# A change to a kernel

A Trainium2 kernel in raw Bass. Each change is traced through the code before it is run; then its result is given, and at the end why.

## The inputs

From the reference program:

~~~python
kernel_name = 'mk_decoder_postln_d4_seqx_r8_9a095b'
~~~

The reference program's inputs, by name, type and shape:

~~~text
x: float32 [16, 128, 128]
ctx_1024: float32 [16, 128, 128]
mask_BxSxS2_ik1: int32 [16, 128, 128]
mask_BxS2_if1: int32 [16, 128]
L0_attn_W_ih: float32 [80, 128]
L0_attn_W_hh: float32 [80, 20]
L0_attn_b_ih: float32 [80]
L0_attn_b_hh: float32 [80]
L0_attn_W_mu: float32 [3, 20]
L0_attn_b_mu: float32 [3]
L0_attn_W_sig: float32 [1, 20]
L0_attn_b_sig: float32 [1]
L0_xattn_Wq: float32 [128, 128]
L0_xattn_bq: float32 [128]
L0_xattn_Wk: float32 [128, 128]
L0_xattn_bk: float32 [128]
L0_xattn_Wv: float32 [128, 128]
L0_xattn_bv: float32 [128]
L0_xattn_Wo: float32 [128, 128]
L0_xattn_bo: float32 [128]
L0_ffn_g_info: float32 [12, 2, 128]
L0_ffn_W_qkv: float32 [128, 384]
L0_ffn_W_proj: float32 [128, 128]
L0_ffn_b_proj: float32 [128]
L1_attn_Wqkv: float32 [384, 128]
L1_attn_bqkv: float32 [384]
L1_attn_Wout: float32 [128, 128]
L1_attn_bout: float32 [128]
L1_attn_gamma: float32 [128]
L1_attn_beta: float32 [128]
L1_xattn_Wq: float32 [128, 128]
L1_xattn_bq: float32 [128]
L1_xattn_Wk: float32 [128, 128]
L1_xattn_bk: float32 [128]
L1_xattn_Wv: float32 [128, 128]
L1_xattn_bv: float32 [128]
L1_ffn_ln1_g: float32 [128]
L1_ffn_ln1_b: float32 [128]
L1_ffn_w1: float32 [512, 128]
L1_ffn_b1: float32 [512]
L1_ffn_ln2_g: float32 [512]
L1_ffn_ln2_b: float32 [512]
L1_ffn_w2: float32 [128, 512]
L1_ffn_b2: float32 [128]
L2_attn_q_w1: float32 [128, 512]
L2_attn_q_b1: float32 [512]
L2_attn_q_w2: float32 [512, 128]
L2_attn_q_b2: float32 [128]
L2_attn_k_w1: float32 [128, 512]
L2_attn_k_b1: float32 [512]
L2_attn_k_w2: float32 [512, 128]
L2_attn_k_b2: float32 [128]
L2_attn_v_w1: float32 [128, 512]
L2_attn_v_b1: float32 [512]
L2_attn_v_w2: float32 [512, 128]
L2_attn_v_b2: float32 [128]
L2_attn_proj_w: float32 [128, 128]
L2_attn_proj_b: float32 [128]
L2_xattn_Wq: float32 [128, 128]
L2_xattn_bq: float32 [128]
L2_xattn_Wk: float32 [128, 128]
L2_xattn_bk: float32 [128]
L2_xattn_Wv: float32 [128, 128]
L2_xattn_bv: float32 [128]
L2_xattn_Wo: float32 [128, 128]
L2_xattn_bo: float32 [128]
L2_ffn_ln1_g: float32 [128]
L2_ffn_ln1_b: float32 [128]
L2_ffn_w1: float32 [512, 128]
L2_ffn_b1: float32 [512]
L2_ffn_ln2_g: float32 [512]
L2_ffn_ln2_b: float32 [512]
L2_ffn_w2: float32 [128, 512]
L2_ffn_b2: float32 [128]
L3_attn_Wq: float32 [128, 128]
L3_attn_bq: float32 [128]
L3_attn_Wk: float32 [128, 8]
L3_attn_bk: float32 [8]
L3_attn_Wv: float32 [128, 8]
L3_attn_bv: float32 [8]
L3_attn_Wo: float32 [128, 128]
L3_attn_bo: float32 [128]
L3_xattn_ln_m_g: float32 [128]
L3_xattn_ln_m_b: float32 [128]
L3_xattn_ln_l_g: float32 [128]
L3_xattn_ln_l_b: float32 [128]
L3_xattn_Wq: float32 [128, 1024]
L3_xattn_Wkv: float32 [128, 2048]
L3_xattn_Wout: float32 [1024, 128]
L3_ffn_Wg: float32 [8, 128]
L3_ffn_W1: float32 [8, 512, 128]
L3_ffn_b1: float32 [8, 512]
L3_ffn_Wo: float32 [128, 256]
L3_ffn_bo: float32 [128]
~~~

## The kernel

This version passes the check below. Parts that the changes do not touch are left out, as marked.

~~~python
import math
from contextlib import ExitStack
import numpy as np
import concourse.bass as bass
from concourse import mybir
F32 = mybir.dt.float32
BF16 = mybir.dt.bfloat16
I32 = mybir.dt.int32
ACT = mybir.ActivationFunctionType
ALU = mybir.AluOpType
AXX = mybir.AxisListType.X
BATCH, TOK, DIM, HEADS = 16, 128, 128, 16
HD = DIM // HEADS
# ... lines 14 to 16 left out
LSTM_H, REG = 20, 5
FF = 512
EXPERTS, XH, XD = 8, 16, 64
# ... lines 20 to 22 left out
REG_ROWS = HEADS * REG
# ... lines 24 to 28 left out
class Columns:
    def __init__(self, *sizes):
        self.at, end = {}, 0
# ... lines 32 to 35 left out
    def __call__(self, name, of=0, width=None):
        a, n = self.at[name]
        return slice(a + of, a + (n if width is None else of + width))
# ... lines 39 to 54 left out
CONST = Columns(("ident", 128), ("rel", 128), ("tri", 128), ("triT", 128), ("causal", 128),
                ("cos", 128), ("sin", 128), ("headmask", HEADS), ("tilemask", 4), ("foldmask", 4), ("blockmask", 128),
                ("regsel", 128), ("notreg", 1), ("regscale", 1), ("minushalf", 16),
                ("step", 128), ("earlier", 64), ("seqmask", BATCH), ("second", 1))
VAUG = slice(0, 512)
ARENA = 11200
ATT = Columns(("kept", 512), ("x", 128), ("c", 128), ("xcT", 128), ("qT", 128), ("kT", 128),
              ("wide", 512), ("P", 2048), ("PT", 2048), ("O", 128), ("OnT", 128), ("r", 128),
              ("m", 16), ("rec", 16), ("stats", 8), ("mv", 4), ("rstd", 1), ("m2", 4),
              ("regq", REG_ROWS))
# ... lines 65 to 69 left out
MLP_TOK = MLP_SEQS * TOK
MLP = Columns(("kept", 512), ("xT", 2 * MLP_TOK), ("G", 6 * FF))
assert MLP.size <= QKV_KEPT
LAT = Columns(("n", 256), ("nT", 256), ("qT", 1024), ("kT", 2048),
              ("V", 2 * XH * XD), ("P", 2048), ("PT", 2048), ("O", 1024), ("r", 128),
              ("m", 16), ("rec", 16), ("stats", 16), ("mv", 4), ("rstd", 4))
MOE = Columns(("sig", 768), ("t", 1024), ("acc", 512), ("accT", 512), ("base", 256), ("r", 256), ("stats", 12), ("mv", 4),
              ("rstd", 2))
MOE_AT = LAT.at["kT"][0]
assert MOE_AT + MOE.size <= LAT.at["PT"][0]
FF1 = Columns(("xn", 128), ("xnT", 128), ("u", FF), ("uT", FF), ("xb", 128), ("r", 128), ("stats", 18), ("mv", 6),
              ("rstd", 3))
assert QKV_KEPT + FF1.size <= ARENA
FF2 = Columns(("h", 128), ("hbT", 64), ("u", FF), ("n", FF), ("nbT", FF // 2), ("xb", 128), ("r", 128), ("stats", 18),
              ("mv", 6), ("rstd", 3), ("peak", 2), ("unit", 2), ("scale", 2), ("back", 2))
assert QKV_KEPT + FF2.size <= ARENA
LIN = Columns(("xT", 128), ("e", 256), ("f", 256), ("wide", 512), ("PT", 1024), ("OT", 512), ("O", 128), ("OnT", 128),
              ("rec", 16), ("xb", 128), ("yg", 128), ("r", 128), ("stats", 12), ("mv", 4), ("rstd", 2))
LIN_AT = QKV_KEPT + 1344
assert LIN_AT + LIN.size <= ARENA
for c in (ATT, MLP, LAT):
    assert c.size <= ARENA
def decoder(nc, x_tok, x_T, ctx_tok, ctx_T, mask, mask_row, w_early, w_late, w_last, w_rest, bias, cols, rows,
            const, out, last=S_MOE):
    ctx = ExitStack()
    with ctx:
        def sb(name, shape, dt=F32):
            return ctx.enter_context(nc.sbuf_tensor(name, shape, dt))
        def sem(name):
            return ctx.enter_context(nc.semaphore(name))
        x_all = sb("x_all", [128, BATCH, DIM])
        xT_all = sb("xT_all", [128, BATCH, TOK])
        ctx_all = xT_all
        ctxT_all = sb("ctxT_all", [128, BATCH, TOK])
        maskadd = sb("maskadd", [128, BATCH, TOK], BF16)
        WA = sb("WA", [128, max(W_EARLY.size, W_LATE.size)])
        WB = sb("WB", [128, W_REST.size])
        bias3 = sb("bias3", [128, 128 * BIAS_COLS], BF16)
        minus_round = sb("minus_round", [128, 1])
        plus_round = sb("plus_round", [128, 1])
        half_b = sb("half_b", [128, 128], BF16)
        R = sb("R", [128, ROWS.size])
        C = sb("C", [128, CONST.size])
        arena = [sb(f"arena{s}", [128, ARENA]) for s in range(2)]
        ident_b = sb("ident_b", [128, 128], BF16)
        causal_b = sb("causal_b", [128, 128], BF16)
        ones_b = sb("ones_b", [128, 128], BF16)
        negrow_b = sb("negrow_b", [128, REG_ROWS], BF16)
        tern_up = sb("tern_up", [128, FF], BF16)
        tern_down = sb("tern_down", [128, 4, DIM], BF16)
        small = sb("small", [128, 112])
        bcols = sb("bcols", [128, COLS.size])
        gates = sb("gates", [LSTM_H, 5, BATCH])
        prod = sb("prod", [LSTM_H, 2, BATCH])
        hid = [sb(f"hid{k}", [128, BATCH]) for k in range(2)]
        mu_cols = sb("mu_cols", [128, 4, BATCH])
        m_cols = [sb(f"m_cols{s}", [128, 128], BF16) for s in range(2)]
        m_rows = [sb(f"m_rows{s}", [128, 128], BF16) for s in range(2)]
        pick_b = sb("pick_b", [128, 4, 128], BF16)
        comb = sb("comb", [128, BATCH, EXPERTS])
        comb_sum = sb("comb_sum", [128, BATCH])
        mrow = sb("mrow", [128, BATCH, TOK], BF16)
        ps = [[ctx.enter_context(nc.psum_tensor(f"ps{s}_{k}", [128, 512], F32)) for k in range(4)]
              for s in range(2)]
        ident = C[:, CONST("ident")]
        def cst(name):
            return C[:, CONST(name)]
        def heads(ap, h=4):
            return ap.rearrange("p (h k) -> p h k", h=h)
        first_in = sem("first_in")
        bias_rows = sem("bias_rows")
        loaded = sem("loaded")
        bias_in = sem("bias_in")
        mask_in = sem("mask_in")
        late_in = sem("late_in")
        rest_in = sem("rest_in")
        stored = sem("stored")
        seq_done = sem("seq_done")
        const_b = sem("const_b")
        bias_cut = sem("bias_cut")
        rows_zero = sem("rows_zero")
        w_sum = sem("w_sum")
        w_mean = sem("w_mean")
        w_tern = sem("w_tern")
        gates_sum = sem("gates_sum")
        gates_tanh = sem("gates_tanh")
        cell_new = sem("cell_new")
        cell_tanh = sem("cell_tanh")
        hid_new = sem("hid_new")
        musig_sum = sem("musig_sum")
        scan_exp = sem("scan_exp")
        scan_out = sem("scan_out")
        scan_ps = sem("scan_ps")
        scan_cols = sem("scan_cols")
        pos_sq = sem("pos_sq")
        pos_w = sem("pos_w")
        pos_masked = sem("pos_masked")
        pos_T = sem("pos_T")
        pos_T_sb = sem("pos_T_sb")
        staged = sem("staged")
        xT_ps = sem("xT_ps")
        xT_sb = sem("xT_sb")
        y_ps = sem("y_ps")
        var_ok = sem("var_ok")
        rstd_ok = sem("rstd_ok")
        qkv_ps = sem("qkv_ps")
        qk_sb = sem("qk_sb")
        v_sb = sem("v_sb")
        s_ps = sem("s_ps")
        pT_sb = sem("pT_sb")
        oT_ps = sem("oT_ps")
        oT_sb = sem("oT_sb")
        o_ps = sem("o_ps")
        o_sb = sem("o_sb")
        on_ps = sem("on_ps")
        on_sb = sem("on_sb")
        q_wide = sem("q_wide")
        m_cut = sem("m_cut")
        mT_ps = sem("mT_ps")
        mT_sb = sem("mT_sb")
        sT_ps = sem("sT_ps")
        y_read = sem("y_read")
        sim_q = sem("sim_q")
        sim_mid = sem("sim_mid")
        sim_rows = sem("sim_rows")
        reg_ps = sem("reg_ps")
        reg_m = sem("reg_m")
        reg_e = sem("reg_e")
# ... lines 198 to 291 left out
        def v_(s, cols, name, of=0, width=None):
            return arena[s][:, cols(name, of, width)]
        def add_bias(out_ap, name, of=0, width=None, stop=True):
            return nc.tensor.matmul(out_ap, ones_b[:, :], bias3[:, BIAS(name, of, width)],
# ... lines 296 to 305 left out
        def rstd(pool, wait_sem, done_sem, run, i, s, cols, n=1, d=0):
            pool.wait_ge(wait_sem, nth(run, i, s + d))
            nc.gpsimd.tensor_tensor(v_(s, cols, "rstd", 0, n), v_(s, cols, "mv", 1, 2 * n - 1)[:, ::2] if n > 1
                                    else v_(s, cols, "mv", 1, 1),
                                    cst("minushalf")[:, 0:n], ALU.pow).then_inc(done_sem, 1)
# ... lines 311 to 317 left out
        def norm(dve, s, cols, dst, src, at=0):
            return nc.vector.tensor_scalar(dst, src, v_(s, cols, "mv", 2 * at, 1),
                                           v_(s, cols, "rstd", at, 1), ALU.subtract, ALU.mult)
        def norm_affine(dve, s, cols, dst, src, gamma, beta, at=0):
# ... lines 322 to 352 left out
        ORDER = (1, 2, 3, 0)
        BIASED = (1, 3)
        WIDE_Q, OT, TURN = 0, 512, 1280
        T_ORDER = (2, 0, 3, 1)
# ... lines 357 to 403 left out
        def satt_pool(pool, sub, kind):
            st = st_run[sub]
            def wides(n):
# ... lines 407 to 416 left out
                nc.gpsimd.tensor_tensor(heads(v_(n % 2, ATT, "P", WIDE_Q, 512)),
                                        src.unsqueeze(1).broadcast_to([128, 4, 128]),
                                        cst("tilemask").unsqueeze(2).broadcast_to([128, 4, 128]),
                                        ALU.mult).then_inc(q_wide, 1)
            def finish(n):
                pool.wait_ge(var_ok, of_run(tail_run[sub], n))
                nc.gpsimd.tensor_tensor(v_(n % 2, ATT, "rstd"), v_(n % 2, ATT, "mv", 1, 1), cst("minushalf")[:, 0:1],
                                        ALU.pow).then_inc(rstd_ok, 1)
            def side(n):
                nc.gpsimd.tensor_scalar(side_of(n), side_T[:, 1, :], cst("seqmask")[:, n:n + 1], None,
# ... lines 427 to 444 left out
        def satt_pe(pe, sub, kind, W, name, bias_name, mask_kind, out_w=384, out_name=None):
            out_name = out_name or name
            a, st = att_run[sub], st_run[sub]
            def rows(t):
                return slice(32 * t, 32 * t + 32)
            def keys_of(n):
                return kept_of(sub, n, 1) if kind == "kept" else v_(n % 2, ATT, "kT")
            def entered(n):
                if sub == S_X0:
                    pe.wait_ge(var_ok, of_run(tail_run[S_LSTM], BATCH - 2 + n))
                elif sub == S_X2 and n == 1:
                    pe.wait_ge(y_read, of_run(st_run[S_SELF2], BATCH - 2))
                elif sub == S_MQA and n == 0:
# ... lines 458 to 465 left out
            def front_qk(n):
# ... lines 467 to 473 left out
                for m, (w, of, src) in enumerate(parts):
                    o = ps[n % 2][1][:, 128 * m:128 * m + 128]
                    nc.tensor.matmul(o, W[:, name_cols(w, of, 128)], src, start=True, stop=False,
                                     skip_group_check=True)
                    mm = nc.tensor.matmul(o, bias3[:, BIAS(w, of, 128)], ones_b[:, :], start=False, stop=True,
                                          skip_group_check=True)
                mm.then_inc(qkv_ps, 1)
            def front_v(n):
                if kind == "kept":
                    return
                o = v_part(sub, n)
                nc.tensor.matmul(o, ctxT_all[:, n, :] if kind == "cross" else v_(n % 2, ATT, "xcT"),
                                 W[:, name_cols(name, 256, 128)], start=True, stop=False, skip_group_check=True)
                add_bias(o, bias_name, 256, 128).then_inc(qkv_ps, 1)
            def scores(n):
                z = n % 2
                pe.wait_ge(q_wide, of_run(st, n))
                if kind == "kept":
                    pe.wait_ge(kept_sb, kept_count(sub, n, 1))
                    if n == 1:
                        pe.wait_ge(kept_sb, kept_count(sub, BATCH - 1, 2))
                else:
                    pe.wait_ge(v_sb, of_run(a, n))
                if sub == S_REG:
                    pe.wait_ge(reg_Tsb, n + 1)
                if n == 0:
                    if sub == S_REG:
                        pe.wait_ge(kept_sb, kept_count(S_REG, 4, 2))
                        pe.wait_ge(y_read, of_run(st_run[S_X0], BATCH - 1))
                    if sub == S_X2:
                        pe.wait_ge(y_read, of_run(st_run[S_SELF2], BATCH - 1))
                elif n == 1:
                    if sub == S_MQA:
                        pe.wait_ge(f_var, LIN_STEPS + F1_STEPS + f2_count(BATCH + F2_R - 1))
                if n > 1:
                    pe.wait_ge(o_sb, of_run(a, n - 2))
                if n > 2:
                    pe.wait_ge(y_read, of_run(st, n - 3))
                for j in range(4):
                    for t in ORDER:
                        mm = nc.tensor.matmul(ps[z][t][:, 128 * j:128 * j + 128],
                                              v_(z, ATT, "P", WIDE_Q + 128 * j, 128)[rows(t), :],
                                              keys_of(n)[rows(t), :], start=j == 0,
                                              stop=mask_kind is None, skip_group_check=True)
                        if mask_kind is None and j == 3:
                            mm.then_inc(s_ps, 1)
                if mask_kind == "sides":
                    pe.wait_ge(side_ok, n + 1)
                    for t in ORDER:
                        nc.tensor.matmul(heads(ps[z][t][:, :]), side_T[rows(t), 0, :],
                                         side_of(n)[rows(t), :].unsqueeze(1).broadcast_to([32, 4, 128]), start=False,
                                         stop=True, skip_group_check=True).then_inc(s_ps, 1)
                elif mask_kind is not None:
                    for t in ORDER:
                        r = (maskadd[:, n:n + 1, :].broadcast_to([128, 4, 128])
                             if mask_kind == "full" else causal_b[:, :].unsqueeze(1).broadcast_to([128, 4, 128]))
                        nc.tensor.matmul(heads(ps[z][t][:, :]), ident_b[:, :], r, start=False, stop=True,
                                         skip_group_check=True).then_inc(s_ps, 1)
            def maxima_T(n):
                pe.wait_ge(m_cut, of_run(st, n))
                if sub == S_REG and n == 0:
                    pe.wait_ge(kept_sb, kept_count(S_REG, BATCH - 1, 2))
                nc.tensor.matmul(ps[(n + 1) % 2][2][:, 0:128], m_cols[n % 2][:, :], ident_b[:, :], start=True,
                                 stop=True, skip_group_check=True).then_inc(mT_ps, 1)
            def scores_T(n):
                s = n % 2
                for t in T_ORDER:
                    nc.tensor.matmul(ps[s][t][:, :], keys_of(n)[rows(t), :], v_(s, ATT, "P", WIDE_Q, 512)[rows(t), :],
                                     start=True, stop=False, skip_group_check=True)
                if mask_kind == "sides":
                    for t in T_ORDER:
                        nc.tensor.matmul(heads(ps[s][t][:, :]), side_of(n)[rows(t), :],
                                         side_T[rows(t), 0, :].unsqueeze(1).broadcast_to([32, 4, 128]), start=False,
# ... lines 547 to 556 stand in the diff
                for j in range(4):
                    for t in banks:
                        mm = nc.tensor.matmul(ps[s][t][:, 128 * j:128 * j + 128], pick_b[rows(t), j, :],
                                              m_rows[s][rows(t), :], start=False, stop=True, skip_group_check=True)
                        if j == 3:
                            mm.then_inc(sT_ps, 1)
            def values(n, banks):
                s = n % 2
                va = own_heads(s)
                for t in banks:
                    if t == T_ORDER[0]:
                        pe.wait_ge(v_sb, of_run(a, n))
                    pe.wait_ge(pT_sb, of_run(a, n, GROUPS, T_ORDER.index(t) + 1))
                    for j in range(4):
                        mm = nc.tensor.matmul(ps[s][2][PAD * j:PAD * (j + 1), t * 128:(t + 1) * 128],
                                              va[:, 4 * t + j, :], v_(s, ATT, "PT", 128 * (4 * t + j), 128),
                                              start=True, stop=True, skip_group_check=True)
                if banks == T_ORDER[2:]:
                    mm.then_inc(oT_ps, 1)
            def heads_T(n):
                s = n % 2
                pe.wait_ge(oT_sb, of_run(a, n))
                for t in range(GROUPS):
                    mm = nc.tensor.transpose(ps[s][3][:, t * 128:(t + 1) * 128],
                                             v_(s, ATT, "P", OT + 128 * t, 128), ident)
                mm.then_inc(o_ps, 1)
            def turned(n):
                pe.wait_ge(o_sb, of_run(a, n))
                to = ps[(n + 1) % 2][0][:, 256:384]
                if sub != S_REG:
                    nc.tensor.transpose(to, v_(n % 2, ATT, "O"), ident).then_inc(on_ps, 1)
                    return
                pe.wait_ge(reg_om, n + 1)
                nc.tensor.matmul(to, v_(n % 2, ATT, "O"), ident, start=True, stop=False, skip_group_check=True)
                nc.tensor.matmul(to, reg_(n, "wide")[0:REG_ROWS, :], cst("regsel")[0:REG_ROWS, :], start=False, stop=True,
                                 skip_group_check=True).then_inc(on_ps, 1)
            def output(n):
                pe.wait_ge(on_sb, of_run(a, n))
                y = ps[(n + 1) % 2][0][:, 384:512]
                nc.tensor.matmul(y, v_(n % 2, ATT, "OnT"), W[:, name_cols(out_name, out_w, 128)], start=True, stop=False,
                                 skip_group_check=True)
                mm = add_bias(y, bias_name, 384, 128) if bias_name else add_bias(y, "reg_out" if sub == S_REG else "self2_out")
                mm.then_inc(y_ps, 1)
            def reg_scores(n):
                pe.wait_ge(side_ok, n + 1)
                pe.wait_ge(reg_q, n // 4 + 1)
                bank = ps[n % 2][1][0:REG_ROWS, 0:128]
                nc.tensor.matmul(bank, reg_rows[:, REG_ROWS * n:REG_ROWS * n + REG_ROWS], keys_of(n), start=True, stop=False,
                                 skip_group_check=True)
                return nc.tensor.matmul(bank, negrow_b[0:32, :], side_of(n)[0:32, :], start=False, stop=True,
                                        skip_group_check=True)
            def reg_keep(k):
# ... lines 609 to 611 left out
                elif k == -1:
# ... lines 613 to 615 left out
            def reg_turn(n):
                pe.wait_ge(reg_e, n + 1)
                nc.tensor.transpose(ps[n % 2][1][:, 128:128 + REG_ROWS], reg_(n, "x")[0:REG_ROWS, :],
                                    ident[0:REG_ROWS, 0:REG_ROWS]).then_inc(reg_T, 1)
            def reg_values(n):
                pe.wait_ge(v_sb, of_run(a, n))
                return nc.tensor.matmul(ps[(n - 1) % 2][1][0:REG_ROWS, 256:384], reg_(n, "c", REG_ROWS),
                                        own_heads(n % 2)[:, :, 0:HD], start=True, stop=True, skip_group_check=True)
            early = T_ORDER if sub == S_MQA else T_ORDER[:2]
            for k in att_steps():
# ... lines 626 to 638 left out
                if has(k):
                    if len(early) < GROUPS:
                        fold_T(k, T_ORDER[2:])
                    values(k, T_ORDER[:2])
# ... lines 643 to 648 left out
                if has(k):
                    values(k, T_ORDER[2:])
# ... lines 651 to 671 left out
        def satt_act(act, sub, kind):
            a, st = att_run[sub], st_run[sub]
            for k in att_steps():
# ... lines 675 to 678 left out
                if sub == S_REG and has(k + 1):
                    act.wait_ge(reg_T, k + 2)
                    nc.scalar.copy(reg_(k + 1, "c", REG_ROWS), ps[(k + 1) % 2][1][:, 128:128 + REG_ROWS]).then_inc(reg_Tsb, 1)
                if has(k):
                    for m, t in enumerate(T_ORDER):
# ... lines 684 to 715 left out
                if sub == S_REG and has(n):
                    act.wait_ge(reg_m, n + 1)
                    nc.scalar.activation(reg_(n, "x")[0:REG_ROWS, :], ps[n % 2][1][0:REG_ROWS, 0:128], ACT.Exp,
                                         bias=reg_(n, "m2", 1)[0:REG_ROWS, :], scale=SCALE,
                                         accum_out=v_(s, ATT, "m2", 1, 1)[0:REG_ROWS, :]).then_inc(reg_e, 1)
# ... lines 721 to 727 left out
        def satt_dve(dve, sub, kind):
            a, st = att_run[sub], st_run[sub]
            def rope(n):
# ... lines 731 to 733 left out
                for dst, at, table in ((qk, 0, "cos"), (turn, 256, "sin")):
                    nc.vector.tensor_tensor(heads(dst, 2), heads(ps[z][1][:, at:at + 256], 2),
                                            cst(table).unsqueeze(1).broadcast_to([128, 2, 128]), ALU.mult)
                dve.drain()
                nc.vector.tensor_tensor(qk, qk, turn, ALU.add).then_inc(qk_sb, 1)
            def maxima(n, of, to):
                z = n % 2
                for m in range(of, to):
                    t = ORDER[m]
                    dve.wait_ge(s_ps, of_run(a, n, GROUPS, m + 1))
                    nc.vector.tensor_reduce(v_(z, ATT, "m", 4 * t, 4), heads(ps[z][t][:, :]), AXX, ALU.max)
            def cut_up(n):
                m = heads(v_(n % 2, ATT, "m"))
# ... lines 747 to 751 left out
            def divided(n):
# ... lines 753 to 758 left out
                to, each = v_(z, ATT, "O").rearrange("p (h d) -> p h d", d=HD), rec.unsqueeze(2).broadcast_to([128, HEADS, HD])
                if sub == S_REG:
                    nc.vector.scalar_tensor_tensor(to, o[:, :, 0:HD], cst("regscale"), each, ALU.mult,
                                                   ALU.mult).then_inc(o_sb, 1)
                    return
                nc.vector.tensor_tensor(to, o[:, :, 0:HD], each, ALU.mult).then_inc(o_sb, 1)
# ... lines 765 to 775 left out
            def reg_masked(n):
                m2 = v_(n % 2, ATT, "m2")
                nc.vector.reciprocal(m2[0:REG_ROWS, 3:4], m2[0:REG_ROWS, 1:2])
                dve.drain()
                nc.vector.scalar_tensor_tensor(reg_(n, "wide")[0:REG_ROWS, :], ps[(n - 1) % 2][1][0:REG_ROWS, 256:384],
                                               m2[0:REG_ROWS, 3:4], cst("blockmask")[0:REG_ROWS, :], ALU.mult,
                                               ALU.mult).then_inc(reg_om, 1)
            def reg_max(n):
                m2 = v_(n % 2, ATT, "m2")
                nc.vector.tensor_reduce(m2[0:REG_ROWS, 2:3], ps[n % 2][1][0:REG_ROWS, 0:128], AXX, ALU.max)
                dve.drain()
                nc.vector.tensor_scalar(m2[0:REG_ROWS, 0:1], m2[0:REG_ROWS, 2:3], -SCALE, None, ALU.mult).then_inc(reg_m, 1)
# ... lines 788 to 800 left out
                if has(k - 2):
                    normed(k - 2)
                if has(k + 1):
                    maxima(k + 1, 2, 4)
                    cut_up(k + 1)
                if sub == S_REG and k + 1 < BATCH:
                    dve.wait_ge(reg_ps, k + 3)
                    if has(k + 1):
                        reg_masked(k + 1)
                    if has(k + 2):
                        reg_max(k + 2)
        xt_run = {S_X0: 0, S_X1: 1, S_X2: 2, S_MQA: 3, S_LAT: 4}
        staged_run = {S_LSTM: 0, S_X1: 1}
        att_run = {S_X0: 0, S_REG: 1, S_SELF2: 2, S_X2: 3, S_MQA: 4}
        qkv_run = {S_X0: 0, S_X2: 1, S_MQA: 2}
        qk_run = {S_X0: 0, S_X2: 1, S_MQA: 2}
        st_run = {S_X0: 0, S_REG: 1, S_SELF2: 2, S_X2: 3, S_MQA: 4}
        kept_run = {S_REG: 0, S_SELF2: 1}
        mid_run = {S_LSTM: 0, S_LAT: 1}
        tail_run = {S_LSTM: 0, S_X0: 1, S_REG: 2, S_X1: 3, S_SELF2: 4, S_X2: 5,
                    S_MQA: 6, S_LAT: 7, S_MOE: 8}
        def name_cols(name, of=0, width=None):
            c = W_EARLY if name in W_EARLY.at else W_REST if name in W_REST.at else W_LATE
            return c(name, of, width)
        def loads(sp):
            sp.dma_start(bias_cols[:, :], bias).then_inc(bias_in, 16)
            sp.dma_start(WA[:, 0:164], w_early[:, 0:164]).then_inc(first_in, 16)
            sp.dma_start(C[:, :], const).then_inc(first_in, 16)
            sp.dma_start(xT_all[:, :, :], x_T).then_inc(first_in, 16)
            sp.wait_ge(bias_cut, 1)
            sp.wait_ge(rows_zero, 1)
            for k in range(3):
                sp.dma_start(bias3[k:k + 1, 0:LSTM_BIAS], bias_parts[0:LSTM_ROWS, k, :]).then_inc(bias_rows, 16)
            sp.dma_start(R[:, :], rows).then_inc(loaded, 16)
            sp.dma_start(WA[:, W_EARLY("ff1_up", 0, 2 * FF)], w_early[:, W_EARLY("ff1_up", 0, 2 * FF)]).then_inc(loaded, 16)
            sp.dma_start(WB[:, :], w_rest).then_inc(loaded, 16)
            sp.dma_start(x_all[:, :, :], x_tok).then_inc(loaded, 16)
            sp.dma_start(bcols[:, :], cols).then_inc(rest_in, 16)
            sp.dma_start(arena[1][:, 0:2048].bitcast(I32), mask).then_inc(mask_in, 16)
            sp.dma_start(arena[1][0:1, 2048:4096].bitcast(I32), mask_row).then_inc(mask_in, 16)
            sp.wait_ge(rows_zero, 2)
            for k in range(3):
                sp.dma_start(bias3[k:k + 1, LSTM_BIAS:], bias_parts[LSTM_ROWS:128, k, :]).then_inc(rest_in, 16)
            sp.dma_start(ctxT_all[:, :, :], ctx_T).then_inc(rest_in, 16)
            a, b = 164, W_EARLY.at["ff1_up"][0]
            sp.dma_start(WA[:, a:b], w_early[:, a:b]).then_inc(rest_in, 16)
            a = W_EARLY.at["mlp_up"][0]
            sp.dma_start(WA[:, a:W_EARLY.size], w_early[:, a:]).then_inc(rest_in, 16)
        loads_first, loads_early, loads_rest = 3, 4, 7
        LSTM_BIAS = LSTM_ROWS * BIAS_COLS
        ABS_FROM, MEAN_AT, MEAN_FROM = 16, 25, 26
        TERN = (("ff1_up", 0), ("ff1_down", 1), ("ff2_up", 2), ("ff2_down", 3))
        def W_of(name, of=0, width=None):
            return (WA if name in W_EARLY.at or name in W_LATE.at else WB)[:, name_cols(name, of, width)]
        SUMS = (0, 96)
        def abs_act(act, n):
            if n == 0:
                act.wait_ge(loaded, 16 * loads_early)
            (name, k), half = TERN[n // 2], n % 2
            nc.scalar.activation(abs_out[:, 256 * half:256 * half + 256], W_of(name, 256 * half, 256), ACT.Abs,
                                 accum_out=small[:, SUMS[half] + k:SUMS[half] + k + 1])
            act.drain()
            act.sem_inc(w_sum, 1)
        def mean_pe(pe):
            pe.wait_ge(w_sum, 2 * len(TERN))
            for half, at in enumerate(SUMS):
                mm = nc.tensor.matmul(ps[1][1][:, 0:4], ones_f[:, :], small[:, at:at + 4], start=half == 0, stop=half == 1)
            mm.then_inc(w_mean, 1)
        def start_dve(dve):
            nc.vector.memset(ones_f[:, :], 1.0)
            nc.vector.memset(ones_b[:, :], 1.0)
            for k in range(2):
                nc.vector.memset(hid[k][:, :], 0.0)
            nc.vector.memset(gates[:, :, :], 0.0)
            nc.vector.memset(half_b[:, :], 0.5)
            nc.vector.memset(minus_round[:, :], -ROUND)
            nc.vector.memset(plus_round[:, :], ROUND)
            for s in range(2):
                nc.vector.memset(m_cols[s][:, :], 0.0)
            dve.wait_ge(bias_in, 16)
            hi, mid, lo = (bias_parts[:, k, :] for k in range(3))
            b = bias_cols[:, :]
            nc.vector.tensor_copy(hi, b)
            dve.drain()
            nc.vector.tensor_tensor(b, b, hi, ALU.subtract)
            dve.drain()
            nc.vector.tensor_copy(mid, b)
            dve.drain()
            nc.vector.tensor_tensor(lo, b, mid, ALU.subtract).then_inc(bias_cut, 1)
            dve.wait_ge(first_in, 16 * loads_first)
            nc.vector.tensor_copy(ident_b[:, :], ident)
            nc.vector.tensor_copy(causal_b[:, :], cst("causal"))
            nc.vector.tensor_copy(pick_b[:, :, :], cst("foldmask").unsqueeze(2).broadcast_to([128, 4, 128]))
            nc.vector.tensor_copy(negrow_b[:, :], cst("second").broadcast_to([128, REG_ROWS]))
            ih, hh, ms = W_of("ih"), W_of("hh"), W_of("musig")
            nc.vector.tensor_scalar(ih[:, 0:60], ih[:, 0:60], 0.5, None, ALU.mult)
            nc.vector.tensor_scalar(hh[:, 0:60], hh[:, 0:60], 0.25, None, ALU.mult)
            nc.vector.tensor_scalar(hh[:, 60:80], hh[:, 60:80], 0.5, None, ALU.mult)
            nc.vector.tensor_scalar(ms, ms, 0.5, None, ALU.mult)
            dve.drain()
            dve.sem_inc(const_b, 1)
        def mean_dve(dve, n):
            mean, inv, back = small[:, 4:8], small[:, 8:12], small[:, 12:16]
            if n == 0:
                g = R[:, ROWS("g_query")]
                nc.vector.tensor_tensor(gsq[:, :], g, g, ALU.mult)
                return
            dve.drain()
            if n == 1:
                nc.vector.tensor_reduce(small[:, 16:32], gsq[:, :].rearrange("p (h d) -> p h d", d=HD), AXX, ALU.add)
            elif n == 2:
                dve.wait_ge(w_mean, 1)
                nc.vector.tensor_scalar(mean, ps[1][1][:, 0:4], 1.0 / (DIM * FF), 1e-5, ALU.mult, ALU.max)
            elif n == 3:
                nc.vector.reciprocal(inv, mean)
            else:
                nc.vector.reciprocal(back, inv).then_inc(w_mean, 1)
        ones_f = arena[0][:, KEPT_END:KEPT_END + 128]
        bias_cols = arena[1][:, 4096:4096 + BIAS_COLS]
        bias_parts = arena[1][:, 4352:4352 + (3 * BIAS_COLS + 1) // 2].bitcast(BF16)[:, 0:3 * BIAS_COLS].rearrange(
            "p (k n) -> p k n", k=3)
        gsq = arena[1][:, 8192:8320]
        abs_out = arena[1][:, 8320:8320 + FF]
        sim_all = arena[0][:, KEPT_END + 128:KEPT_END + 640].rearrange("p (a b h) -> p a b h", a=2, b=BATCH)
        pos4 = arena[0][:, KEPT_END + 640:KEPT_END + 704].rearrange("p (a b) -> p a b", a=4)
        sides = arena[0][:, KEPT_END + 704:KEPT_END + 960].rearrange("p (s t c) -> p s t c", s=2, t=4)
        side_T = arena[0][:, KEPT_END + 960:KEPT_END + 1088].bitcast(BF16).rearrange("p (s q) -> p s q", s=2)
        reg_rows = arena[1][:, KEPT_END:KEPT_END + BATCH * REG_ROWS]
        sim_y = arena[1][:, KEPT_END + 1280:KEPT_END + 1536]
        sim_z = arena[1][:, KEPT_END + 1536:KEPT_END + 1792]
        def start_pool(pool):
            bias_words, mrow_words = bias3[:, :].bitcast(I32), mrow[:, :, :].rearrange("p b k -> p (b k)").bitcast(I32)
            nc.gpsimd.memset(bias_words[:, 0:128], 0).then_inc(rows_zero, 1)
            pool.wait_ge(bias_cut, 1)
            nc.gpsimd.memset(bias_words[:, 128:], 0).then_inc(rows_zero, 1)
            nc.gpsimd.memset(mrow_words, 0)
            pool.wait_ge(mask_in, 32)
            step = 14
            def gap():
                nonlocal step
                step += 1
                pool.wait_ge(hid_new, step)
            m32, m32_row = arena[1][:, 0:2048].bitcast(I32), arena[1][0:1, 2048:4096].bitcast(I32)
            for b in range(BATCH):
                gap()
                nc.gpsimd.tensor_scalar(maskadd[:, b, :], m32[:, TOK * b:TOK * b + TOK], 0.0, NEG, ALU.is_equal, ALU.mult)
# ... lines 947 to 952 left out
            nc.gpsimd.tensor_tensor(small[:, 32:48], small[:, 16:32], cst("minushalf"), ALU.pow)
# ... lines 954 to 956 left out
            nc.gpsimd.tensor_tensor(g3, g3, small[:, 32:48].unsqueeze(2).broadcast_to([128, HEADS, HD]), ALU.mult)
            for name, k in TERN:
                rounded = {2: tern_up[:, :], 3: tern_down[:, :, :].rearrange("p a d -> p (a d)")}.get(k, abs_out[:, :])
                def quarters(f):
                    pool.drain()
                    for q in range(4):
                        gap()
                        c = slice(128 * q, 128 * q + 128)
# ... lines 965 to 1029 left out
        def lstm_pe(pe):
# ... lines 1031 to 1053 left out
            for g in range(TOK):
# ... lines 1055 to 1066 left out
                elif HALF <= k < HALF + 4 and it + 1 < TOK // STEPS:
# ... lines 1068 to 1092 left out
        def lstm_dve(dve):
# ... lines 1094 to 1112 left out
            nc.vector.tensor_tensor(z, ms_bank[0:BATCH, :].rearrange("p (t n) -> p t n", n=4),
                                    R[0:BATCH, ROWS("mu_b")].unsqueeze(1).broadcast_to([BATCH, TOK, 4]), ALU.add)
# ... lines 1115 to 1119 left out
            nc.vector.tensor_tensor(scan_t[:, 2, :], scan_t[:, 2, :], cst("step")[0:BATCH, :], ALU.mult)
# ... lines 1121 to 1155 left out
        def pos_act(act):
            def front(i, d):
                for s in range(2):
# ... lines 1159 to 1161 left out
                    nc.scalar.activation(v_(s, ATT, "P", 0, 128), cst("rel"), ACT.Square,
# ... lines 1163 to 1187 left out
        def pos_dve(dve):
            def front(i, d):
                for s in range(2):
                    dve.wait_ge(pos_w, nth(0, i, s + d))
                    nc.vector.tensor_tensor(v_(s, ATT, "P", 128, 128), v_(s, ATT, "P", 0, 128), cst("tri"),
# ... lines 1193 to 1298 left out
        def sim_product(pool, g):
# ... lines 1300 to 1302 left out
            nc.gpsimd.tensor_tensor(heads(sim_(g, "dot")), heads(sim_(g, "q")),
                                    R[:, ROWS("g_query")].unsqueeze(1).broadcast_to([128, 4, 128]),
                                    ALU.mult).then_inc(sim_dot, 1)
        def reg_queries(pool, g):
            pool.wait_ge(kept_sb, 3 * g + 1)
            q = arena[g // 2][:, QKV_KEPT + 1536 * (g % 2):QKV_KEPT + 1536 * (g % 2) + 512]
            nc.gpsimd.tensor_tensor(
                reg_rows[:, 4 * REG_ROWS * g:4 * REG_ROWS * (g + 1)].rearrange("p (b h r) -> p b h r", b=4, h=HEADS),
                heads(q)[:, :, 0:REG].unsqueeze(2).broadcast_to([128, 4, HEADS, REG]),
                cst("headmask").unsqueeze(1).unsqueeze(3).broadcast_to([128, 4, HEADS, REG]),
# ... lines 1313 to 1322 left out
        def sim_dve(dve):
# ... lines 1324 to 1375 left out
            notreg = cst("notreg")
# ... lines 1377 to 1386 left out
            for side in range(2):
                nc.vector.tensor_copy(sides[:, side, :, :],
                                           pos4[:, 2 * side:2 * side + 2, :].rearrange("p a b -> p (a b)").unsqueeze(1)
                                           .broadcast_to([128, 4, 32]))
# ... lines 1391 to 1498 left out
        def f1_(n, name, of=0, width=None):
            c = FF1(name, of, width)
# ... lines 1501 to 1505 left out
        def ff1_pool(pool):
# ... lines 1507 to 1510 left out
            for k in f1_steps():
# ... lines 1512 to 1515 left out
                nc.gpsimd.tensor_tensor(f1_(k, "rstd", 0, taken), f1_(k, "mv", 1, 2 * taken - 1)[:, ::2],
                                        cst("minushalf")[:, 0:taken], ALU.pow).then_inc(f_rstd, 1)
# ... lines 1518 to 1608 left out
        def f2_(n, name, of=0, width=None):
            c = FF2(name, of, width)
# ... lines 1611 to 1617 left out
        def ff2_pool(pool):
            for k in f2_steps():
                if k < BATCH + F2_R:
                    taken = 1 if k < 0 else 2 if k < F2_R else 3
                    pool.wait_ge(f_var, LIN_STEPS + F1_STEPS + f2_count(k))
                    nc.gpsimd.tensor_tensor(f2_(k, "rstd", 0, taken), f2_(k, "mv", 1, 2 * taken - 1)[:, ::2],
                                            cst("minushalf")[:, 0:taken], ALU.pow).then_inc(f_rstd, 1)
# ... lines 1625 to 1755 left out
        def lin_(n, name, of=0, width=None):
            c = LIN(name, of, width)
# ... lines 1758 to 1771 left out
        def lin_pool(pool):
            for k in lin_steps():
                n = k + 1
                if seq(n):
                    pool.wait_ge(lin_f, n + 1)
                    nc.gpsimd.tensor_tensor(heads(lin_(n, "wide")),
                                            lin_(n, "f", 0, 128).unsqueeze(1).broadcast_to([128, 4, 128]),
                                            cst("tilemask").unsqueeze(2).broadcast_to([128, 4, 128]),
# ... lines 1780 to 1785 left out
                if a < b:
                    pool.wait_ge(f_var, lin_count(k))
                    nc.gpsimd.tensor_tensor(lin_(k, "rstd", a, b - a), lin_(k, "mv", 2 * a + 1, 2 * (b - a) - 1)[:, ::2],
                                            cst("minushalf")[:, 0:b - a], ALU.pow).then_inc(f_rstd, 1)
# ... lines 1790 to 1792 left out
        def lin_pe(pe):
            def rows(t):
                return slice(32 * t, 32 * t + 32)
            def scores(n):
                pe.wait_ge(lin_wide, n + 1)
                for t in DVE_BANKS + ACT_BANKS:
                    mm = nc.tensor.matmul(s_bank[t][:, :], lin_(n, "f", 128, 128)[rows(t), :], lin_(n, "wide")[rows(t), :],
# ... lines 1800 to 1802 left out
                for t in ACT_BANKS:
                    nc.tensor.matmul(heads(s_bank[t][:, :]), causal_b[:, :],
                                     ident_b[:, :].unsqueeze(1).broadcast_to([128, 4, 128]), start=False, stop=True,
# ... lines 1806 to 1811 left out
            def project(n):
# ... lines 1813 to 1817 left out
                for of in (0, 128):
                    o = qkv_bank[:, of:of + 128]
                    nc.tensor.matmul(o, W_of("lin", of, 128), xT, start=True, stop=False, skip_group_check=True)
                    nc.tensor.matmul(o, bias3[:, BIAS("lin", of, 128)], ones_b[:, :], start=False, stop=True,
# ... lines 1822 to 1899 left out
        def lin_dve(dve):
            o_heads = o_bank[:, :].rearrange("p (h d) -> p h d", d=PAD)
            for k in lin_steps():
# ... lines 1903 to 1916 left out
                if seq(k):
                    for m, t in enumerate(DVE_BANKS):
                        dve.wait_ge(lin_s, len(DVE_BANKS) * k + m + 1)
                        nc.vector.tensor_tensor(heads(lin_PT(t)), heads(s_bank[t][:, :]),
                                                cst("triT").unsqueeze(1).broadcast_to([128, 4, 128]),
# ... lines 1922 to 1937 left out
                if seq(o):
                    nc.vector.tensor_tensor(lin_(o, "O").rearrange("p (h d) -> p h d", d=HD), o_heads[:, :, 0:HD],
                                            lin_(o, "rec").unsqueeze(2).broadcast_to([128, HEADS, HD]),
# ... lines 1941 to 2046 left out
        def lat_pool(pool):
            def shares(i, s, d, u):
                z = (s + d) % 2
                for x in range(2):
                    pool.wait_ge(l_rec, nth(0, i, s + d, 8, 2 * u + x + 1))
                    p = P_of(z, u, x).rearrange("p (j k) -> p j k", j=2)
                    nc.gpsimd.tensor_tensor(p, p, v_(z, LAT, "rec", 4 * u + 2 * x, 2).unsqueeze(2).broadcast_to([128, 2, 256]),
# ... lines 2054 to 2088 left out
        def lat_pe(pe):
# ... lines 2090 to 2113 left out
            def scores(i, s, d, u):
# ... lines 2115 to 2121 left out
                for j in range(2):
                    for x in range(2):
                        rows = slice(XD * x, XD * x + XD)
                        mm = nc.tensor.matmul(score_bank(u, x)[:, 256 * j:256 * j + 256],
                                              v_(z, LAT, "qT", 128 * (2 * u + j), 128)[rows, :], kT[rows, 2 * u + j, :],
# ... lines 2127 to 2160 left out
            def front_0(i, s, d, first=False):
# ... lines 2162 to 2165 left out
                elif not first:
# ... lines 2167 to 2395 left out
        moe_xT = maskadd[:, :, :].rearrange("p b k -> p (b k)").bitcast(F32)
# ... lines 2397 to 2492 left out
        def moe_dve(dve):
# ... lines 2494 to 2499 left out
            def each(ap):
                return ap.unsqueeze(2).broadcast_to([128, 4, EXPERTS])
            def route(g, piece):
                c = comb[:, 4 * g:4 * g + 4, :]
                c2 = c.rearrange("p b e -> p (b e)")
                mine = by_seq(p).unsqueeze(3).broadcast_to(cube)
                other = by_seq(p).unsqueeze(2).broadcast_to(cube)
# ... lines 2507 to 2514 left out
                elif piece == 2:
                    nc.vector.tensor_tensor(by_seq(l), by_seq(l), each(top), ALU.subtract).then_inc(gate_sub, 1)
                elif piece == 3:
# ... lines 2518 to 2521 left out
                elif piece == 4:
                    nc.vector.tensor_reduce(top, by_seq(p), AXX, ALU.add)
                elif piece == 5:
                    nc.vector.reciprocal(top, top)
                elif piece == 6:
                    nc.vector.tensor_tensor(by_seq(p), by_seq(p), each(top), ALU.mult)
                elif piece == 7:
                    nc.vector.tensor_tensor(eq, other, mine, ALU.is_equal)
                elif piece == 8:
                    nc.vector.tensor_tensor(gt, other, mine, ALU.is_gt)
                elif piece == 9:
                    early = cst("earlier").rearrange("p (e f) -> p e f", e=EXPERTS).unsqueeze(1).broadcast_to(cube)
                    nc.vector.tensor_tensor(eq, eq, early, ALU.mult)
                elif piece == 10:
                    nc.vector.tensor_tensor(gt, gt, eq, ALU.add)
                elif piece == 11:
                    nc.vector.tensor_reduce(rank, gt.rearrange("p b e f -> p (b e) f"), AXX, ALU.add)
                elif piece == 12:
                    nc.vector.scalar_tensor_tensor(p, rank, 1.5, p, ALU.is_lt, ALU.mult)
                elif piece == 13:
                    nc.vector.tensor_reduce(top, by_seq(p), AXX, ALU.add)
                elif piece == 14:
                    nc.vector.tensor_scalar(top, top, 1e-9, None, ALU.add)
                elif piece == 15:
                    nc.vector.reciprocal(top, top)
                elif piece == 16:
# ... lines 2548 to 2600 left out
        def moe_pool(pool):
            def finish(n):
                pool.wait_ge(var_ok, of_run(tail_run[S_MOE], n))
                nc.gpsimd.tensor_tensor(moe_("rstd", n, 1), moe_("mv", n, 2)[:, 1:2], cst("minushalf")[:, 0:1],
# ... lines 2605 to 2623 left out
        def _(sp):
            loads(sp)
            if on(S_LAT):
                sp.wait_ge(seq_done, all_done + BATCH * S_SELF2)
                sp.dma_start(WA[:, 0:W_LATE.size], w_late).then_inc(late_in, 16)
                sp.dma_start(ctx_all[:, :, :], ctx_tok).then_inc(late_in, 16)
            sp.wait_ge(rest_in, 16 * loads_rest)
            if on(S_MOE):
                half = EXPERTS * FF // 2
                sp.wait_ge(late_in, 32)
                sp.wait_ge(seq_done, all_done + BATCH * S_X2)
                sp.dma_start(ctxT_all[:, :, :].rearrange("p b t -> p (b t)"), w_last[:, half:2 * half]).then_inc(late_in, 16)
                sp.wait_ge(seq_done, all_done + BATCH * S_MQA)
                sp.dma_start(WB[:, 0:half], w_last[:, 0:half]).then_inc(late_in, 16)
                sp.dma_start(WB[:, half:half + EXPERTS], w_last[:, 2 * half:]).then_inc(late_in, 16)
            for n in (7, 13, 15):
                at = {7: 0, 13: 8, 15: 14}[n]
                sp.wait_ge(seq_done, ready(last + 1, n))
                sp.dma_start(out[:, at:n + 1, :], x_all[:, at:n + 1, :]).then_inc(stored, 16)
            sp.wait_ge(stored, 48)
# ... lines 2644 to 2674 left out
        def _(pe):
# ... lines 2676 to 2679 left out
            if on(S_X0):
                satt_pe(pe, S_X0, "cross", WA, "x0", "x0", "full")
# ... lines 2682 to 2698 left out
            if on(S_MQA):
                satt_pe(pe, S_MQA, "self", WB, "mqa", "mqa", "causal")
# ... lines 2701 to 2763 left out
def constants():
# ... lines 2765 to 2769 left out
    row = p.astype(np.float32)
# ... lines 2771 to 2774 left out
    put("causal", np.where(p[None, :] <= p[:, None], 0.0, BIG))
# ... lines 2776 to 2786 left out
    r = np.arange(REG_ROWS)
# ... lines 2788 to 2791 left out
    put("minushalf", np.full((128, 16), -0.5))
    put("step", np.broadcast_to((row + 1) / np.float32(TOK), (128, 128)))
    put("seqmask", p[:, None] % BATCH == np.arange(BATCH)[None, :])
    put("second", (p[:, None] // BATCH) % 2 == 1)
    e = np.arange(EXPERTS)
    put("earlier", np.broadcast_to((e[None, :] < e[:, None]).reshape(1, -1), (128, 64)))
    return c
def kernel(**inputs):
# ... lines 2800 to 2850 left out
    rows = np.concatenate([
# ... lines 2852 to 2855 left out
    arrays = {
# ... lines 2857 to 2861 left out
        "bias": bias.reshape(128, BIAS_COLS), "cols": cols.reshape(COLS.size, 128).T, "rows": np.repeat(rows[None], 128, 0),
# ... lines 2863 to 2873 left out
~~~

## The check

Each version is built for the chip and then run in the instruction-level simulator with its race detector on. The run must end, and the outputs must be finite and agree with the reference within bounds. A version can fail by a data race, a semaphore race, a deadlock, NaN or inf, wrong values, a read of memory that it has not written, or a refusal by the build. The simulator fills memory that was never written with NaN and refuses most reads of bytes that still belong to an earlier tile.

## Change 1, to the kernel above

~~~diff
--- before.py
+++ after.py
@@ -547,10 +547,12 @@
                                          stop=False, skip_group_check=True)
                 elif mask_kind is not None:
                     l = causal_b[:, :] if mask_kind == "causal" else maskadd[:, n, :]
-                    for t in T_ORDER:
-                        nc.tensor.matmul(heads(ps[s][t][:, :]), l,
-                                         ident_b[:, :].unsqueeze(1).broadcast_to([128, 4, 128]), start=False,
-                                         stop=False, skip_group_check=True)
+                    for d in range(4):
+                        for t in T_ORDER:
+                            q = rows((t + d) % 4)
+                            nc.tensor.matmul(heads(ps[s][t][:, :])[:, :, q], l[q, :],
+                                             ident_b[q, q].unsqueeze(1).broadcast_to([32, 4, 32]), start=False,
+                                             stop=False, skip_group_check=True)
             def fold_T(n, banks):
                 s = n % 2
                 pe.wait_ge(mT_sb, of_run(st, n))
~~~

### Trace

1. The diff has one hunk, in `scores_T`, branch `elif mask_kind is not None`. Four K=128 mask matmuls, one per bank in `T_ORDER`, become sixteen K=32 matmuls. The loop is `d` in 0..3 outside and `t` in (2, 0, 3, 1) inside, with `q = rows((t + d) % 4)`. It reads `l[q, :]` and `ident_b[q, q]`, and writes columns `q` of each 128-column group in `ps[s][t]`. No semaphore changes. The printed calls with kinds "full" and "causal" are S_X0 and S_MQA.

2. Shapes. `l[q, :]` is 32 partitions by 128 columns, bf16. `ident_b[q, q]` broadcasts to [32, 4, 32], 128 moving columns. The output is [128, 4, 32], strided inside one 2 KiB bank. The operands start at 0, 32, 64 or 96, both on the same partitions, as `pick_b[rows(t), j, :]` and `m_rows[s][rows(t), :]` already do. The output starts at partition 0. These are legal.

3. Is the sum still the same? The old product gives out[k, j, c] = l[c, k]. The new one sums p over block `q` and gives l[c, k] for c in `q` only. For t=2 the blocks are 2, 3, 0, 1 as `d` runs; for t=1 they are 1, 2, 3, 0. Each column gets its mask once, so the values agree.

4. Do the accumulation bits survive? The `start=True` score matmul writes all 512 columns of bank `t`, so its bits are set over 128 partitions. Every mask piece has `start=False` and adds, and `fold_T` then adds. No new clear occurs, so this suspicion ends in agreement with the old flags.

5. Who wrote the inputs? `ident_b` and `causal_b` are written in `start_dve` before `const_b`. The new reads are sub-blocks of what the old matmuls read at the same place in the queue, so no read moves before its writer.

6. Which row tile writes which bank? Score matmuls use `keys_of(n)[rows(t), :]`, so row tile t writes bank t. `fold_T` uses `pick_b[rows(t), j, :]`, row tile t into bank t. The sides branch is also `rows(t)` into `ps[s][t]`. The old mask was a K=128 matmul that spans all row groups and overlaps whichever row tile came before it.

7. The new trips, as (bank, row tile): d=0 gives (2,2), (0,0), (3,3), (1,1). d=1 gives (2,3), (0,1), (3,0), (1,2). d=2 gives (2,0), (0,2), (3,1), (1,3). d=3 gives (2,1), (0,3), (3,2), (1,0). Inside one `d`, banks and row tiles are all distinct. Across trips, bank 2 is written by row tiles 2, 3, 0, 1, and then again by row tile 2 in `fold_T`.

8. Does anything order these writes? There is no wait inside the loop. The Trainium skill's PSUM page says different row tiles may not access one bank at the same time, that the ISA cannot restrict it, and that software must synchronise them; measured violations raise error 1004 or give wrong sums. All four partition quadrants coincide here, and the rule names the bank, so disjoint columns do not help.

9. Does the rotation separate them in time? (2,2) at d=0 and (2,3) at d=1 are four issues apart. (2,3) shares row tile 3 with (3,3), issued third, and so probably queues behind it. The TensorE page says matmuls start and end in program order, so (2,2) ends no later than (3,3). For (0,1) the preceding (1,1) shares its row tile. Physical overlap may therefore be avoided by this chain. That relies on row-group occupancy and not on a semaphore, and a detector asking for synchronisation between row tiles need not credit it.

10. The boundary to `fold_T`: (2,1) at d=3 is followed by row tile 2 into bank 2 after `pe.wait_ge(mT_sb, of_run(st, n))`. The body of the step loop, which fixes what runs between them, is partly left out. That wait does not sit between the sixteen pieces in any case.

11. Downstream, ACT reads after `sT_ps`, incremented by the j=3 matmul of `fold_T`. Counts are unchanged, so no wait starves.

12. Weighing: values, bits, shapes and semaphore counts hold. The open point is different row tiles writing one bank with no semaphore, starting with (2,2) then (2,3) in the first sequence of S_X0. The printed score matmuls, sides branch and `fold_T` otherwise keep row tile t with bank t. The forecast is a reported PSUM conflict; a pass would rest on the rotation being accepted as order.

Verdict before the run: it fails with a data race (chance of passing: 32 in 100).

### Result

The version failed with a data race.

~~~text
PsumBankConflict: PSUM bank conflict (core 0): PE WRITE(ps0_2) and the earlier PE WRITE(ps0_2) both use PSUM bank 2, partitions 0-31, and nothing orders them: the earlier instruction is PE instruction #916 and engine PE is only synchronized with PE instructions through #904. PSUM collision: two Tensor Engine matmuls from different row tiles (stationary operands at SBUF partitions 64 and 96, tiling mode 32x128) write the same PSUM bank quadrant (partitions 0-127 and 0-127) without ordering. The PE array runs different row tiles of one tiling mode concurrently; on trn2 this is NRT error 1004 (PSUM_COLLISION) at 4 or more fp32 columns per matmul and silently wrong sums at 1-2 columns.
Prior Instruction I-2755 :  PE Matmult out=[dt.float32@ps0_2_set+64:[[512, 128], [128, 4], [1, 32]]] in=[dt.bfloat16@ident_b_set+8256:[[128, 32], [0, 4], [1, 32]], dt.bfloat16@maskadd_set+131072:[[2048, 32], [1, 128]]] start_tensor_calc=False stop_tensor_calc=False tile_size=(32, 128) tile_position=(64, 0) 
Current Instruction I-2759 :  PE Matmult out=[dt.float32@ps0_2_set+96:[[512, 128], [128, 4], [1, 32]]] in=[dt.bfloat16@ident_b_set+12384:[[128, 32], [0, 4], [1, 32]], dt.bfloat16@maskadd_set+196608:[[2048, 32], [1, 128]]] start_tensor_calc=False stop_tensor_calc=False tile_size=(32, 128) tile_position=(96, 0) 
~~~

## Trying a fix

Steps 7, 8 and 10 found it: I-2755 is d=0, t=2 (SBUF partition 64), I-2759 is d=1, t=2 (partition 96), four issues later in bank 2. Each round, the last before `fold_T` included, has to complete before the next; a drain supplies that.

~~~diff
--- before.py
+++ after.py
@@ -554,4 +554,5 @@
                                              ident_b[q, q].unsqueeze(1).broadcast_to([32, 4, 32]), start=False,
                                              stop=False, skip_group_check=True)
+                        pe.drain()
             def fold_T(n, banks):
                 s = n % 2
~~~

Within a round the four banks and row tiles are distinct, and `pe.drain()` makes each round finish before another row tile enters its bank, also before `fold_T`. Round 0 keeps the score matmuls' row tiles. No semaphore count, value or address changes, and a drain waits only for issued work, so no deadlock arises. The remaining risk is whether the detector credits a drain on PE as it does on the other engines. Chance of passing: 84 in 100.

The patched version passed the check.

The run confirms that the checker credits `pe.drain()` as order between the rounds; the patched version was not run on a chip. The patch cures the fault and keeps all sixteen K=32 pieces. It gives up overlap between rounds, other banks included. Whether the drain after `d = 3` is needed was not tested alone: `mT_sb` might already order `fold_T`, depending on the left-out step loop.

## Why change 1 failed

The deciding rule is in the message and on the skill's PSUM page: different row tiles may not write one bank at the same time, and software must order them. Before the change, the K=128 mask matmul filled all row groups, and the K=32 matmuls around it kept row tile `t` with bank `t`.

The failing version was not run on a chip either. The message names error 1004, but row-group occupancy and program order may keep the writes apart.

The trace in hindsight. The forecast was right, by the real cause. Steps 7 and 8 decided it, and both hold: "bank 2 is written by row tiles 2, 3, 0, 1" with no wait inside the loop. Step 9 left open whether the rotation counts as order; the failing run settles that for the checker, which credits no such chain, and leaves the chip open. Step 10 rested partly on the left-out step loop, and the named pair does not depend on it.

To carry over. When a full-K matmul is split into pieces on different row tiles, list (bank, partition quadrants, row tile) for every trip: one quadrant of a bank must keep one row tile, or something such as a semaphore or a drain must order the change, even if the pieces write disjoint columns.
